# A change to a kernel

A Trainium2 kernel in Tile for eight cores. Each change is traced through the code before it is run; then its result is given, and at the end why.

## The inputs

From the reference program:

~~~python
kernel_name = 'mk_adaln_d1_jaxref_r8_0d9c51'
~~~

The reference program's inputs, by name, type and shape, before any split over the cores:

~~~text
L0_attn_x: bfloat16 [2, 1024, 256]
L0_attn_Wq: bfloat16 [256, 256]
L0_attn_bq: bfloat16 [256]
L0_attn_Wk: bfloat16 [256, 256]
L0_attn_bk: bfloat16 [256]
L0_attn_Wv: bfloat16 [256, 256]
L0_attn_bv: bfloat16 [256]
L0_attn_Wo: bfloat16 [256, 256]
L0_attn_bo: bfloat16 [256]
L0_ffn_gate_w: bfloat16 [32, 256]
L0_ffn_w1: bfloat16 [32, 256, 176]
L0_ffn_w2: bfloat16 [32, 176, 256]
L0_ffn_w3: bfloat16 [32, 256, 176]
L0_ffn_sw1: bfloat16 [256, 352]
L0_ffn_sw2: bfloat16 [352, 256]
L0_ffn_sw3: bfloat16 [256, 352]
L0_c: bfloat16 [2, 256]
L0_wmod: bfloat16 [256, 1536]
~~~

## The kernel

This version passes the check below.

~~~python
import numpy as np
import concourse.bass as bass
import concourse.tile as tile
from concourse import mybir
import ml_dtypes
BF = mybir.dt.bfloat16
F32 = mybir.dt.float32
ACTF = mybir.ActivationFunctionType
ALU = mybir.AluOpType
AX = mybir.AxisListType
GROUPS = [list(range(8))]
NE = 32
NI = 176
CAP = 256.0
TINY = float(np.finfo(np.float32).tiny)
def input_shard_spec():
    ax = ("core_a", "core_b", "hbm")
    return {
        "L0_attn_x": (None, ax, None),
        "L0_attn_Wq": (None, ax),
        "L0_attn_Wk": (None, ax),
        "L0_attn_Wv": (None, ax),
        "L0_attn_bq": (ax,),
        "L0_attn_bk": (ax,),
        "L0_ffn_w1": (ax, None, None),
        "L0_ffn_w3": (ax, None, None),
    }
def _tables():
    bf = ml_dtypes.bfloat16
    ratio = np.float32(2.0 ** (-8.0 / 16))
    slopes = (ratio ** np.arange(1, 17, dtype=np.float32)).astype(np.float32)
    dist = np.arange(1 - 1024, 1, dtype=np.float32)
    auxr = np.zeros((8, 7, 1024), np.float32)
    for g in range(8):
        auxr[g, 0] = 1.0
        for h in range(2):
            v = (np.float32(4.0) * slopes[2 * g + h] * dist).astype(np.float32)
            hi = v.astype(bf).astype(np.float32)
            r = v - hi
            mid = r.astype(bf).astype(np.float32)
            lo = r - mid
            auxr[g, 1 + 3 * h] = hi
            auxr[g, 2 + 3 * h] = mid
            auxr[g, 3 + 3 * h] = lo
    auxl = np.zeros((7, 128), np.float32)
    for h in range(2):
        q0, k0 = 32 * h, 64 + 32 * h
        auxl[0, q0 + 16:q0 + 19] = 1.0
        auxl[0, k0 + 19:k0 + 22] = 1.0
        auxl[1 + 3 * h, q0 + 19] = -1.0
        for i in range(3):
            auxl[1 + 3 * h + i, k0 + 16 + i] = 1.0
    cw = np.zeros((8, 2, 16), np.float32)
    for p in range(8):
        cw[p, 0, 0:8] = np.arange(8) < p
        cw[p, 1, 0:8] = 1.0
        cw[p, 1, 8:16] = np.arange(8) < p
    ident = np.eye(128, dtype=np.float32)
    neg = -30000.0
    mkk = np.tril(np.full((128, 128), neg, np.float32), -1)
    tri = np.triu(np.ones((128, 128), np.float32), 1)
    ones = np.ones((128, 128), np.float32)
    sel = np.zeros((128, 128), np.float32)
    for h in range(2):
        sel[32 * h:32 * h + 16, h] = 1.0
        sel[64 + 32 * h:64 + 32 * h + 16, 2 + h] = 1.0
    mats = np.stack([ident, mkk, ones, tri, sel, mkk.T], axis=1)
    cw = np.ascontiguousarray(np.broadcast_to(cw[:, None], (8, 128, 2, 16)))
    return auxr.astype(bf), auxl.astype(bf), cw, mats.astype(bf)
def kernel(tc, ins, outs):
    nc = tc.nc
    x = ins["L0_attn_x"]
    out = outs[0]
    auxr_np, auxl_np, cw_np, mats_np = _tables()
    auxr_d = nc.inline_tensor(auxr_np, name="auxrtab")
    auxl_d = nc.inline_tensor(auxl_np, name="auxltab")
    cw_d = nc.inline_tensor(cw_np, name="cwtab")
    negi_d = nc.inline_tensor(np.ascontiguousarray(np.broadcast_to(-np.arange(1, 33, dtype=np.float32), (128, 32))), name="negitab")
    mats_d = nc.inline_tensor(mats_np, name="matstab")
    from contextlib import ExitStack
    with ExitStack() as st:
        sb = st.enter_context(tc.sbuf_pool(name="sb", bufs=1))
        wk = st.enter_context(tc.sbuf_pool(name="wk", bufs=2))
        ps = st.enter_context(tc.psum_pool(name="ps", bufs=1))
        BANK = 2048
        def scores_tile(name):
            return ps.tile([128, 1024], F32, name=name, tag="S", bufs=2, offset=0)
        def hidden_tile(name):
            return ps.tile([128, 1024], F32, name=name, tag="hh", bufs=3, offset=0)
        def bank(name, tag, k, bufs=1, dt=F32):
            return ps.tile([128, 512 if dt == F32 else 1024], dt, name=name, tag=tag, bufs=bufs, offset=k * BANK)
        def coll(dst, src, **kw):
            with tc.collective(replica_groups=GROUPS, shared_outs=[dst], sems=1) as cc:
                (r,) = cc.sems
                inc = cc.remote_dma_broadcast_einops(dst, src, remote_sem=r, **kw)
                cc.wait_inc(r, inc, acquire=[dst])
        wz = sb.tile([128, 512], BF, name="wz")
        nc.vector.memset(wz[:], 0.0)
        xo = sb.tile([128, 2, 256], BF, name="xo")
        nc.sync.dma_start(out=xo[:], in_=x.rearrange("b p d -> p b d"))
        c2 = sb.tile([2, 256], BF, name="c2")
        nc.scalar.dma_start(out=c2[:], in_=ins["L0_c"][:, :])
        mats = sb.tile([128, 6, 128], BF, name="mats")
        nc.scalar.dma_start(out=mats[:], in_=mats_d[:, :, :])
        ident, mkk, ones, tri, sel, mkq = [mats[:, i, :] for i in range(6)]
        wmod = sb.tile([128, 2, 1536], BF, name="wmod")
        wmsrc = ins["L0_wmod"].rearrange("(j p) m -> p j m", p=128)
        nc.scalar.dma_start(out=wmod[:, :, 0:512], in_=wmsrc[:, :, 0:512])
        auxl = sb.tile([128, 128], BF, name="auxl")
        nc.vector.memset(auxl[:], 0.0)
        nc.scalar.dma_start(out=auxl[0:7, :], in_=auxl_d[:, :])
        brow = sb.tile([1, 2, 32], BF, name="brow")
        wqkv = sb.tile([128, 3, 2, 32], BF, name="wqkv")
        for i, n in enumerate(["Wq", "Wk", "Wv"]):
            nc.sync.dma_start(out=wqkv[:, i], in_=ins["L0_attn_" + n].rearrange("(j p) m -> p j m", p=128))
        for i, n in enumerate(["bq", "bk"]):
            nc.sync.dma_start(out=brow[:, i, :], in_=ins["L0_attn_" + n].rearrange("(o m) -> o m", o=1))
        w13m = sb.tile([128, 2, 4, 2, NI], BF, name="w13m")
        for wi, n in enumerate(["w1", "w3"]):
            nc.sync.dma_start(out=w13m[:, wi], in_=ins["L0_ffn_" + n].rearrange("e (p j) i -> p e j i", j=2))
        pid = nc.sync.partition_id()
        auxr = sb.tile([128, 1024], BF, name="auxr")
        nc.vector.memset(auxr[:], 0.0)
        nc.sync.dma_start(out=auxr[0:7, :], in_=auxr_d[bass.ds(pid, 1), :, :].rearrange("g p t -> p (g t)"))
        wo = sb.tile([128, 2, 256], BF, name="wo")
        bvc = sb.tile([128, 2], BF, name="bvc")
        bor = sb.tile([1, 256], BF, name="bor")
        gw = sb.tile([32, 256], BF, name="gw")
        cwt = sb.tile([128, 2, 16], F32, name="cwt")
        negi = sb.tile([128, 32], F32, name="negi")
        def load_small(_):
            return [
                nc.sync.dma_start(out=wmod[:, :, 512:1536], in_=wmsrc[:, :, 512:1536]),
                nc.sync.dma_start(out=wo[:], in_=ins["L0_attn_Wo"].rearrange("(j p) m -> p j m", p=128)),
                nc.sync.dma_start(out=bvc[:], in_=ins["L0_attn_bv"].rearrange("(j p) -> p j", p=128)),
                nc.sync.dma_start(out=bor[:], in_=ins["L0_attn_bo"].rearrange("(o m) -> o m", o=1)),
                nc.sync.dma_start(out=gw[:], in_=ins["L0_ffn_gate_w"][:, :]),
                nc.sync.dma_start(out=cwt[:], in_=cw_d[bass.ds(pid, 1), :, :, :].rearrange("g p a k -> p (g a) k")),
                nc.sync.dma_start(out=negi[:], in_=negi_d[:, :]),
            ]
        w13 = [sb.tile([128, 4, 8, 352], BF, name="w13q%d" % q) for q in range(2)]
        w13o = [sb.tile([128, 4, 352], BF, name="w13o%d" % q) for q in range(2)]
        w2s = sb.tile([128, 47, 256], BF, name="w2s")
        sw13 = sb.tile([128, 2, 2, 352], BF, name="sw13")
        w2flat = ins["L0_ffn_w2"].rearrange("e i d -> (e i) d").rearrange("(p c) d -> p c d", c=44)
        def load_shared(_):
            return [nc.sync.dma_start(out=sw13[:, wi], in_=ins["L0_ffn_" + n].rearrange("(p j) i -> p j i", j=2))
                    for wi, n in enumerate(["sw1", "sw3"])] + [
                nc.sync.dma_start(out=w2s[:, 44:46, :], in_=ins["L0_ffn_sw2"][0:256, :].rearrange("(c p) d -> p c d", p=128)),
                nc.sync.dma_start(out=w2s[0:96, 46, :], in_=ins["L0_ffn_sw2"][256:352, :])]
        def load_w2(q):
            return [nc.sync.dma_start(out=w2s[:, 22 * q:22 * q + 22, :], in_=w2flat[:, 22 * q:22 * q + 22, :])]
        def own_w13(q, wi, copy):
            for j in range(2):
                copy(out=w13o[q][:, 2 * wi + j, :].rearrange("p (e k c) -> p e k c", e=4, k=4),
                     in_=w13m[:, wi, :, j, :].rearrange("p e (k c) -> p e k c", k=4)[:, :, :, 22 * q:22 * q + 22])
        def send_w13(q, wi, n=1):
            coll(w13[q][:, 2 * wi:2 * wi + 2 * n], w13o[q][:, 2 * wi:2 * wi + 2 * n], repeat="R p a f -> S p a R f")
        mrk = sb.tile([1, 8], BF, name="mrk")
        def gated(slot, src, loads):
            m = nc.gpsimd.tensor_copy(out=mrk[:, slot:slot + 1], in_=src)
            for fn, i in loads:
                for d in fn(i):
                    tc.add_manual_dep(d.ins, m.ins.name, mybir.DependencyInfo(mybir.DependencyClass.Sync, mybir.DependencyReason.DATA), reason="weights behind the exchange")
        done = {}
        heap = []
        def start(t, gen):
            heap.append([t, len(heap), gen])
        def run():
            waiting = []
            now = 0.0
            while heap or waiting:
                assert heap, [w[0] for w in waiting]
                heap.sort(key=lambda e: (e[0], e[1]))
                t, i, gen = heap.pop(0)
                now = max(now, t)
                try:
                    r = next(gen)
                except StopIteration:
                    r = None
                if isinstance(r, str):
                    if r in done:
                        heap.append([now, i, gen])
                    else:
                        waiting.append((r, i, gen))
                elif r is not None:
                    heap.append([now + r, i, gen])
                for w in [w for w in waiting if w[0] in done]:
                    waiting.remove(w)
                    heap.append([now, w[1], w[2]])
        def half(name, dt=F32, late=False):
            t = bank(name, "ml", 7) if late else bank(name, "m", 5, 3)
            return t[:] if dt == F32 else t[:].bitcast(dt)
        st.enter_context(tc.manual_schedule())
        junk = sb.tile([1, 8], F32, name="junk")
        nc.vector.memset(junk[:], 0.0)
        nc.scalar.activation(junk[:], junk[:], ACTF.Tanh)
        mhalf = sb.tile([128, 8], F32, name="mhalf")
        nc.vector.memset(mhalf[:], -0.5)
        wqp = sb.tile([128, 2, 128], BF, name="wqp")
        nc.vector.memset(wqp[:], 0.0)
        vau, kz = [], []
        for b in range(2):
            v = sb.tile([128, 8, 2, 17], BF, name="vau%d" % b)
            nc.vector.memset(v[:], 1.0)
            vau.append(v)
            kz.append(sb.tile([128, 2, 1024], BF, name="kz%d" % b))
        nc.gpsimd.memset(kz[0][:], 0.0)
        th = sb.tile([2, 256], F32, name="th")
        nc.scalar.activation(th[:], c2[:], ACTF.Tanh, scale=0.5)
        sc = sb.tile([2, 256], BF, name="sc")
        def rstd(dst, var):
            nc.vector.tensor_scalar_add(out=dst, in0=var, scalar1=1e-5)
            nc.gpsimd.tensor_tensor(out=dst, in0=dst, in1=mhalf[:, 0:dst.shape[1]], op=ALU.pow)
        def warm(n):
            pw = half("pw")
            for i in range(n):
                nc.tensor.matmul(pw, lhsT=wz[:, 0:128], rhs=wz[:], start=True, stop=True)
        stt = sb.tile([128, 2, 6], F32, name="stt")
        mv = sb.tile([128, 2, 2], F32, name="mv")
        rs = sb.tile([128, 2], F32, name="rs")
        for b in range(2):
            nc.vector.bn_stats(out=stt[:, b, :], in_=xo[:, b, :])
        for b in range(2):
            nc.vector.bn_aggr(out=mv[:, b, :], in_=stt[:, b, :])
        rstd(rs[:], mv[:, :, 1])
        nc.gpsimd.memset(kz[1][:], 0.0)
        nc.vector.scalar_tensor_tensor(out=th[:], in0=th[:], scalar=1.0, in1=c2[:], op0=ALU.add, op1=ALU.mult)
        nc.vector.tensor_scalar_mul(out=sc[:], in0=th[:], scalar1=0.5)
        xn = sb.tile([128, 2, 256], BF, name="xn")
        for b in range(2):
            nc.vector.tensor_scalar(out=xn[:, b, :], in0=xo[:, b, :], scalar1=mv[:, b, 0:1], scalar2=rs[:, b:b + 1], op0=ALU.subtract, op1=ALU.mult)
        warm(11)
        ptp = half("ptp", BF)
        for j in range(2):
            nc.tensor.transpose(ptp[:, 4 * j:4 * j + 2], sc[:, j * 128:(j + 1) * 128], ident[0:2, 0:2])
        scT = sb.tile([128, 2, 2], BF, name="scT")
        nc.vector.tensor_copy(out=scT[:], in_=ptp[:, 0:8].rearrange("p (j k) -> p j k", j=2)[:, :, 0:2])
        pm1 = half("pm1")
        for k in range(4):
            for j in range(2):
                nc.tensor.matmul(pm1[:, 2 * k:2 * k + 2], lhsT=wmod[:, j, k * 128:(k + 1) * 128], rhs=scT[:, j, :], start=j == 0, stop=j == 1)
        sac = sb.tile([128, 2, 2], F32, name="sac")
        cac = sb.tile([128, 2, 2], F32, name="cac")
        pm1v = pm1[:, 0:8].rearrange("p (k j r) -> p k j r", k=2, j=2)
        nc.vector.tensor_copy(out=sac[:], in_=pm1v[:, 0])
        nc.vector.tensor_scalar_add(out=cac[:], in0=pm1v[:, 1], scalar1=1.0)
        hTall = []
        for b in range(2):
            pt = half("pt", BF)
            hTo = sb.tile([128, 2, 128], BF, name="hTo%d" % b)
            for j in range(2):
                nc.tensor.transpose(pt[:, j * 128:(j + 1) * 128], xn[:, b, j * 128:(j + 1) * 128], ident)
            for j in range(2):
                if (j + b) % 2 == 0:
                    nc.vector.tensor_scalar(out=hTo[:, j, :], in0=pt[:, j * 128:(j + 1) * 128], scalar1=cac[:, j, b:b + 1], scalar2=sac[:, j, b:b + 1], op0=ALU.mult, op1=ALU.add)
                else:
                    nc.scalar.activation(hTo[:, j, :], pt[:, j * 128:(j + 1) * 128], ACTF.Identity, scale=cac[:, j, b:b + 1], bias=sac[:, j, b:b + 1])
            ha = sb.tile([128, 8, 256], BF, name="hTall%d" % b)
            hTall.append((ha, hTo))
        def gather_h(b):
            ha, hTo = hTall[b]
            coll(ha[:], hTo[:].rearrange("p j t -> p (j t)"), repeat="R p f -> S p R f")
        gather_h(0)
        gated(3, hTall[1][1][0:1, 0, 0:1], [(load_small, 0)])
        gather_h(1)
        warm(10)
        for i in range(2):
            nc.vector.tensor_copy(
                out=wqp[:, :, 64 * i:64 * i + 64].rearrange("p j (h r) -> p j h r", h=2)[:, :, :, 0:16],
                in_=wqkv[:, i].rearrange("p j (h r) -> p j h r", h=2))
            nc.vector.tensor_copy(
                out=auxl[0:1, 64 * i:64 * i + 64].rearrange("p (h r) -> p h r", h=2)[:, :, 0:16],
                in_=brow[:, i, :].rearrange("p (h r) -> p h r", h=2))
        scB = sb.tile([128, 2, 2, 128], BF, name="scB")
        gab = sb.tile([128, 2, 2, 256], F32, name="gab")
        sbc = sb.tile([128, 2, 2], F32, name="sbc")
        cbc = sb.tile([128, 2, 2], F32, name="cbc")
        gT = sb.tile([128, 2, 32], BF, name="gT")
        bop = sb.tile([1, 256], BF, name="bop")
        gs = sb.tile([128, 2, 256], F32, name="gs")
        g2 = sb.tile([128, 2, 256], F32, name="g2")
        def gains(gi, off):
            pg = half("pg", late=gi == 1)
            for b in range(2):
                for j in range(2):
                    nc.tensor.matmul(pg[:, b * 256:(b + 1) * 256], lhsT=scB[:, j, b], rhs=wmod[:, j, off:off + 256], start=j == 0, stop=j == 1)
            pgv = pg.rearrange("p (b d) -> p b d", b=2)
            nc.vector.tensor_scalar_mul(out=g2[:], in0=pgv, scalar1=2.0)
            yield 0.8 + 0.8 * gi
            nc.vector.tensor_scalar(out=gs[:], in0=g2[:], scalar1=0.0, scalar2=-0.5, op0=ALU.is_ge, op1=ALU.add)
            yield 0.8 * gi
            nc.vector.scalar_tensor_tensor(out=g2[:], in0=g2[:], scalar=-1.0, in1=g2[:], op0=ALU.mult, op1=ALU.max)
            yield 0.8 * gi
            nc.vector.scalar_tensor_tensor(out=gab[:, gi], in0=g2[:], scalar=0.5, in1=gs[:], op0=ALU.max, op1=ALU.mult)
        def mod2():
            for j in range(2):
                nc.vector.tensor_copy(out=scB[:, j], in_=scT[:, j, :].unsqueeze(2).to_broadcast([128, 2, 128]))
            yield from gains(0, 512)
            yield 1.0
            pm2 = half("pm2")
            for k, off in enumerate([768, 1024]):
                for jd in range(2):
                    for j in range(2):
                        nc.tensor.matmul(pm2[:, (2 * k + jd) * 2:(2 * k + jd) * 2 + 2],
                                         lhsT=wmod[:, j, off:off + 256].rearrange("p (q j) -> p j q", j=2)[:, jd, :],
                                         rhs=scT[:, j, :], start=j == 0, stop=j == 1)
            pm2v = pm2[:, 0:8].rearrange("p (k j r) -> p k j r", k=2, j=2)
            nc.vector.tensor_copy(out=sbc[:], in_=pm2v[:, 0])
            nc.vector.tensor_scalar_add(out=cbc[:], in0=pm2v[:, 1], scalar1=1.0)
            yield 0.8
            pgt = half("pgt", BF)
            for j in range(2):
                nc.tensor.transpose(pgt[:, j * 32:(j + 1) * 32], gw[:, :].rearrange("e (q j) -> e j q", j=2)[:, j, :], ident[0:32, 0:32])
            nc.vector.tensor_copy(out=gT[:], in_=pgt[:, 0:64].rearrange("p (j e) -> p j e", j=2))
            yield 0.8
            pbo = half("pbo")
            for j in range(2):
                nc.tensor.matmul(pbo[0:1, 0:256], lhsT=bvc[:, j:j + 1], rhs=wo[:, j, :], start=j == 0, stop=False)
            nc.tensor.matmul(pbo[0:1, 0:256], lhsT=ones[0:1, 0:1], rhs=bor[:, :], start=False, stop=True)
            nc.vector.tensor_copy(out=bop[:], in_=pbo[0:1, 0:256])
            yield 1.0
        def mod3():
            yield "wg0"
            yield 4.0
            yield from gains(1, 1280)
        ENG = [mybir.EngineType.PE, mybir.EngineType.Activation, mybir.EngineType.DVE]
        qT = [sb.tile([128, 1024], BF, name="qk%d" % b) for b in range(2)]
        kT = kz
        sq = [sb.tile([128, 1024], BF, name="sq%d" % b) for b in range(2)]
        oks = [sb.tile([1, 1], mybir.dt.int32, name="ok%d" % b) for b in range(2)]
        def qkv(b):
            ha = hTall[b][0]
            pqks = []
            for hf in range(2):
                cs = slice(hf * 512, hf * 512 + 512)
                pqk = half("pqk")
                nc.tensor.matmul(pqk, lhsT=auxl[:, :], rhs=auxr[:, cs], start=True, stop=False)
                for j in range(2):
                    nc.tensor.matmul(pqk.rearrange("p (r t) -> p r t", r=4), lhsT=wqp[:, j, :],
                                     rhs=ha[:, 4 * hf:4 * hf + 4, j * 128:(j + 1) * 128], start=False, stop=j == 1)
                nc.vector.tensor_copy(out=qT[b][:, cs], in_=pqk)
                if b == 0:
                    nc.scalar.copy(kT[b][0:32, 0, cs], pqk[64:96, :])
                    pqks.append(pqk)
                yield 0.7
            if b == 0:
                for hf in range(2):
                    cs = slice(hf * 512, hf * 512 + 512)
                    nc.vector.tensor_copy(out=kT[b][32:64, 1, cs], in_=pqks[hf][96:128, :])
            else:
                for h in range(2):
                    nc.gpsimd.tensor_copy(out=kT[b][32 * h:32 * h + 32, h, :], in_=qT[b][64 + 32 * h:96 + 32 * h, :])
            pv = half("pv")
            for t in range(8):
                for j in range(2):
                    nc.tensor.matmul(pv[:, t * 32:(t + 1) * 32], lhsT=ha[:, t, j * 128:(j + 1) * 128], rhs=wqkv[:, 2, j], start=j == 0, stop=j == 1)
            nc.vector.tensor_copy(out=vau[b][:, :, :, 0:16], in_=pv[:, 0:256].rearrange("p (t h r) -> p t h r", t=8, h=2))
            done["qkv%d" % b] = 1
        def scores_ok(b):
            yield "qkv%d" % b
            nc.vector.tensor_tensor(out=sq[b][:], in0=qT[b][:], in1=qT[b][:], op=ALU.mult)
            yield 0.8
            pn = half("pn")
            for t in range(8):
                nc.tensor.matmul(pn[:, t * 4:t * 4 + 4], lhsT=sq[b][:, t * 128:(t + 1) * 128], rhs=sel[:, 0:4], start=True, stop=True)
            mx = sb.tile([128, 2], BF, name="mx%d" % b)
            nc.vector.tensor_reduce(out=mx[:], in_=pn[:, 0:32].rearrange("p (t w h) -> p w t h", w=2, h=2), axis=AX.XY, op=ALU.max)
            yield 0.8
            for w in range(2):
                nc.tensor.matmul(pn[0:1, 128 + w * 128:256 + w * 128], lhsT=mx[:, w:w + 1], rhs=ident, start=True, stop=True)
            m1 = sb.tile([1, 2], F32, name="m1%d" % b)
            nc.vector.tensor_reduce(out=m1[:], in_=pn[0:1, 128:384].rearrange("p (w t) -> p w t", w=2), axis=AX.X, op=ALU.max)
            nc.vector.scalar_tensor_tensor(out=m1[:, 0:1], in0=m1[:, 0:1], scalar=1.0, in1=m1[:, 1:2], op0=ALU.mult, op1=ALU.mult)
            nc.vector.tensor_scalar(out=oks[b][:], in0=m1[:, 0:1], scalar1=57600.0, scalar2=None, op0=ALU.is_le)
            done["ok%d" % b] = 1
        def attend_true_max(b, ctx, pcs):
            sp = scores_tile("sp")
            mcol = wk.tile([128, 8, 128], BF, name="mcol", bufs=1)
            nc.vector.memset(mcol[:], 0.0)
            for h in range(2):
                for qi in range(8):
                    n = (qi + 1) * 128
                    for c0 in range(0, n, 512):
                        w = min(512, n - c0)
                        nc.tensor.matmul(sp[:, c0:c0 + w], lhsT=qT[b][:, qi * 128:(qi + 1) * 128], rhs=kT[b][:, h, c0:c0 + w], start=True, stop=True)
                    nc.vector.tensor_tensor(out=sp[:, n - 128:n], in0=sp[:, n - 128:n], in1=mkq, op=ALU.add)
                    mf = wk.tile([128, 1], F32, name="mf")
                    nc.vector.tensor_reduce(out=mf[:], in_=sp[:, 0:n], axis=AX.X, op=ALU.max)
                    c = 32 * h + 20
                    nc.vector.tensor_copy(out=mcol[:, qi, c:c + 1], in_=mf[:])
                    nc.vector.tensor_tensor(out=mcol[:, qi, c + 1:c + 2], in0=mf[:], in1=mcol[:, qi, c:c + 1], op=ALU.subtract)
            for hf in range(2):
                for t in range(4):
                    nc.tensor.matmul(sp[:, t * 128:(t + 1) * 128], lhsT=mcol[:, 4 * hf + t, :], rhs=ident, start=True, stop=True)
                hs = slice(hf * 512, hf * 512 + 512)
                nc.vector.tensor_tensor(out=qT[b][:, hs], in0=qT[b][:, hs], in1=sp[:, 0:512], op=ALU.subtract)
            cx = wk.tile([64, 1024], BF, name="cx", bufs=1)
            for c in range(2):
                for h in range(2):
                    for ki in range(4 * c + 4):
                        k0 = ki * 128
                        q0 = max(c * 512, k0)
                        n = c * 512 + 512 - q0
                        nc.tensor.matmul(sp[:, 0:n], lhsT=kT[b][:, h, k0:k0 + 128], rhs=qT[b][:, q0:q0 + n], start=True, stop=True)
                        if q0 == k0:
                            nc.vector.tensor_tensor(out=sp[:, 0:128], in0=sp[:, 0:128], in1=mkk, op=ALU.add)
                        p = wk.tile([128, 1024], BF, name="pTs", tag="pT%d" % (7 + ki % 2), bufs=1)
                        nc.scalar.activation(p[:, 0:n], sp[:, 0:n], ACTF.Exp, scale=0.25)
                        nc.tensor.matmul(pcs[32 * h:32 * h + 17, q0 - c * 512:512], lhsT=vau[b][:, ki, h, :], rhs=p[:, 0:n], start=ki == 0, stop=ki == 4 * c + 3)
                    nc.vector.tensor_copy(out=cx[32 * h:32 * h + 17, c * 512:c * 512 + 512], in_=pcs[32 * h:32 * h + 17, :])
            pcx = sp[:].bitcast(BF)
            pcxv = pcx[:, 0:512].rearrange("p (t r) -> p t r", t=8)
            for t in range(8):
                for h in range(2):
                    hs = slice(32 * h, 32 * h + 17)
                    nc.tensor.transpose(pcxv[:, t, 32 * h:32 * h + 17], cx[hs, t * 128:(t + 1) * 128], ident[hs, hs])
            for h in range(2):
                rlf = wk.tile([128, 8], F32, name="rl")
                nc.vector.reciprocal(out=rlf[:], in_=pcxv[:, :, 32 * h + 16])
                nc.vector.tensor_tensor(out=ctx[:, :, 16 * h:16 * h + 16], in0=pcxv[:, :, 32 * h:32 * h + 16],
                                        in1=rlf[:].unsqueeze(2).to_broadcast([128, 8, 16]), op=ALU.mult)
        ctxs = [sb.tile([128, 8, 32], BF, name="ctx%d" % b) for b in range(2)]
        COMBOS = [[(0, 0)], [(0, 1), (0, 7)], [(0, 2), (0, 6)], [(0, 3), (0, 5)], [(0, 4), (1, 4)],
                  [(1, 0)], [(1, 1), (1, 7)], [(1, 2), (1, 6)], [(1, 3), (1, 5)]]
        def attend(b):
            q, ctx = qT[b], ctxs[b]
            yield "qkv%d" % b
            if b:
                yield "exp0"
            pT = {}
            pctx = bank("pctx", "pctx", 4)
            pcv = [pctx[:, 136 * h:136 * h + 136].rearrange("p (t r) -> p t r", t=8) for h in range(2)]
            def scores(ci):
                sp = scores_tile("sp")
                off = 0
                for h, ki in COMBOS[ci]:
                    n = 1024 - ki * 128
                    c0 = 0
                    while c0 < n:
                        w = min(n - c0, 512 - (off + c0) % 512)
                        first = c0 == 0
                        nc.tensor.matmul(sp[:, off + c0:off + c0 + w], lhsT=kT[b][:, h, ki * 128:(ki + 1) * 128],
                                         rhs=q[:, ki * 128 + c0:ki * 128 + c0 + w], start=True, stop=not first)
                        if first:
                            nc.tensor.matmul(sp[:, off:off + 128], lhsT=ident, rhs=mkk, start=False, stop=True)
                        c0 += w
                    off += n
                p = wk.tile([128, 1024], BF, name="pT%d" % ci, tag="pT%d" % ci, bufs=1)
                nc.scalar.activation(p[:, 0:off], sp[:, 0:off], ACTF.Exp, scale=0.25)
                off = 0
                for h, ki in COMBOS[ci]:
                    pT[(h, ki)] = p[:, off:off + 1024 - ki * 128]
                    off += 1024 - ki * 128
            def values(h, q0, q1):
                for qi in range(q0, q1):
                    for kk in range(qi + 1):
                        nc.tensor.matmul(pcv[h][:, qi, :], lhsT=pT[(h, kk)][:, (qi - kk) * 128:(qi - kk + 1) * 128],
                                         rhs=vau[b][:, kk, h, :], start=kk == 0, stop=kk == qi)
                if q1 == 8:
                    rl = wk.tile([128, 8], F32, name="rl")
                    nc.vector.reciprocal(out=rl[:], in_=pcv[h][:, :, 16])
                    nc.vector.tensor_tensor(out=ctx[:, :, 16 * h:16 * h + 16], in0=pcv[h][:, :, 0:16],
                                            in1=rl[:].unsqueeze(2).to_broadcast([128, 8, 16]), op=ALU.mult)
            for ci in range(9):
                scores(ci)
                yield 0.95
                if ci == 6:
                    values(0, 0, 5)
                elif ci == 7:
                    values(0, 5, 8)
            done["exp%d" % b] = 1
            yield 0.5 if b else 1.2
            values(1, 0, 5)
            yield 0.3
            values(1, 5, 8)
            yield "ok%d" % b
            yield 0.3
            okr = nc.values_load(oks[b][0:1, 0:1], engines=ENG)
            with tc.If(okr < 1):
                attend_true_max(b, ctxs[b], pctx)
            done["ctx%d" % b] = 1
        x1 = sb.tile([128, 2, 256], F32, name="x1")
        h2T = [sb.tile([128, 2, 128], BF, name="h2T%d" % b) for b in range(2)]
        wg = [sb.tile([128, 32], F32, name="wg%d" % b) for b in range(2)]
        wrep = [sb.tile([128, 128], BF, name="wrep%d" % b) for b in range(2)]
        cna = [sb.tile([128, 8, 32], BF, name="cna%d" % b) for b in range(2)]
        def mid(b):
            yield "ctx%d" % b
            cr = sb.tile([128, 8, 32], BF, name="cr%d" % b)
            coll(cr[:], ctxs[b][:], rearrange="R p S f -> S p R f")
            if b == 0:
                send_w13(1, 0, 2)
            else:
                done["cr1"] = 1
            yield 2.0
            cT = sb.tile([128, 256], BF, name="cT%d" % b)
            pct = half("pct", BF, late=b == 1)
            for j in range(2):
                nc.tensor.transpose(pct[:, j * 128:(j + 1) * 128], cr[:, 4 * j:4 * j + 4, :].rearrange("p r f -> p (r f)"), ident)
            nc.vector.tensor_copy(out=cT[:], in_=pct[:, 0:256])
            yield 0.7
            po = half("po", late=b == 1)
            nc.tensor.matmul(po[:, 0:256], lhsT=ones[0:1, :], rhs=bop[:, :], start=True, stop=False)
            for j in range(2):
                nc.tensor.matmul(po[:, 0:256], lhsT=cT[:, j * 128:(j + 1) * 128], rhs=wo[:, j, :], start=False, stop=j == 1)
            xx = x1[:, b, :]
            nc.vector.tensor_tensor(out=xx, in0=po[:, 0:256], in1=gab[:, 0, b, :], op=ALU.mult)
            nc.vector.tensor_tensor(out=xx, in0=xx, in1=xo[:, b, :], op=ALU.add)
            stt = sb.tile([128, 6], F32, name="sttb%d" % b)
            mv = sb.tile([128, 2], F32, name="mvb%d" % b)
            rs = sb.tile([128, 1], F32, name="rsb%d" % b)
            nc.vector.bn_stats(out=stt[:], in_=xx)
            nc.vector.bn_aggr(out=mv[:], in_=stt[:])
            rstd(rs[:], mv[:, 1:2])
            yield 1.9
            xn2 = sb.tile([128, 2, 128], BF, name="xn2%d" % b)
            nc.vector.tensor_scalar(out=xn2[:].rearrange("p j q -> p q j"), in0=xx, scalar1=mv[:, 0:1], scalar2=rs[:], op0=ALU.subtract, op1=ALU.mult)
            yield 0.8
            pt2 = half("pt2", BF, late=b == 1)
            for j in range(2):
                nc.tensor.transpose(pt2[:, j * 128:(j + 1) * 128], xn2[:, j, :], ident)
            for j in range(2):
                nc.vector.tensor_scalar(out=h2T[b][:, j, :], in0=pt2[:, j * 128:(j + 1) * 128],
                                        scalar1=cbc[:, j, b:b + 1], scalar2=sbc[:, j, b:b + 1], op0=ALU.mult, op1=ALU.add)
            done["h2T%d" % b] = 1
            yield 0.9
            plg = half("plg", late=b == 1)
            for j in range(2):
                nc.tensor.matmul(plg[:, 0:32], lhsT=h2T[b][:, j, :], rhs=gT[:, j, :], start=j == 0, stop=j == 1)
            ew = sb.tile([128, 32], F32, name="ew%d" % b)
            mk = sb.tile([128, 32], BF, name="mk%d" % b)
            m8 = sb.tile([128, 8], F32, name="m8%d" % b)
            nm = sb.tile([128, 1], F32, name="nm%d" % b)
            ssum = sb.tile([128, 1], F32, name="ssum%d" % b)
            key = sb.tile([128, 32], F32, name="key%d" % b)
            nc.vector.tensor_reduce(out=nm[:], in_=plg[:, 0:32], axis=AX.X, op=ALU.max, negate=True)
            nc.scalar.activation(ew[:], plg[:, 0:32], ACTF.Exp, bias=nm[:], accum_out=ssum[:])
            yield 1.6 * b + 0.1
            nc.vector.reciprocal(out=ssum[:], in_=ssum[:])
            nc.vector.tensor_scalar(out=ew[:], in0=ew[:], scalar1=ssum[:], scalar2=None, op0=ALU.mult)
            nc.vector.scalar_tensor_tensor(out=key[:], in0=ew[:], scalar=TINY, in1=negi[:], op0=ALU.is_lt, op1=ALU.mult)
            nc.vector.tensor_tensor(out=key[:], in0=key[:], in1=ew[:], op=ALU.add)
            nc.vector.max(out=m8[:], in_=key[:])
            nc.vector.tensor_scalar(out=mk[:], in0=key[:], scalar1=m8[:, 5:6], scalar2=None, op0=ALU.is_ge)
            yield 2.0
            pcn = half("pcn", late=b == 1)
            nc.tensor.matmul(pcn[:, 0:32], lhsT=ones, rhs=mk[:], start=True, stop=True)
            nc.tensor.matmul(pcn[:, 32:64], lhsT=tri, rhs=mk[:], start=True, stop=True)
            cnt = sb.tile([128, 32], BF, name="cnt%d" % b)
            bas = sb.tile([128, 32], F32, name="bas%d" % b)
            bas2 = sb.tile([128, 32], F32, name="basl%d" % b)
            nc.vector.tensor_copy(out=cnt[:], in_=pcn[:, 0:32])
            nc.vector.tensor_copy(out=bas2[:], in_=pcn[:, 32:64])
            coll(cna[b][:], cnt[:], repeat="R p f -> S p R f")
            done["cna%d" % b] = 1
            nc.vector.tensor_tensor(out=wg[b][:], in0=ew[:], in1=mk[:], op=ALU.mult)
            yield 2.0 + 0.2 * b
            tmpc = sb.tile([128, 32, 8 + 8 * b], F32, name="tmpc%d" % b)
            for bb in range(b + 1):
                nc.vector.tensor_tensor(out=tmpc[:, :, 8 * bb:8 * bb + 8], in0=cna[bb][:].rearrange("p r e -> p e r"),
                                        in1=cwt[:, b, 8 * bb:8 * bb + 8].unsqueeze(1).to_broadcast([128, 32, 8]), op=ALU.mult)
            yield 0.5
            nc.vector.tensor_reduce(out=bas[:], in_=tmpc[:], axis=AX.X, op=ALU.add)
            yield 0.5
            nc.vector.tensor_tensor(out=bas[:], in0=bas2[:], in1=bas[:], op=ALU.add)
            wgb = sb.tile([128, 32, 4], BF, name="wgb%d" % b)
            nc.vector.scalar_tensor_tensor(out=wgb[:], in0=bas[:].unsqueeze(2).to_broadcast([128, 32, 4]), scalar=CAP, in1=wg[b][:].unsqueeze(2).to_broadcast([128, 32, 4]), op0=ALU.is_lt, op1=ALU.mult)
            yield 1.0
            pwr = half("pwr", late=True)
            nc.tensor.matmul(pwr[:, 0:128], lhsT=wgb[:].rearrange("p e k -> p (e k)"), rhs=ident, start=True, stop=True)
            yield 0.5
            nc.vector.tensor_copy(out=wrep[b][:], in_=pwr[:, 0:128])
            done["wg%d" % b] = 1
        every = sb.tile([128, 2, 8, 256], BF, name="every")
        def experts(b):
            yield "h2T%d" % b
            yield "moe0" if b else "ctx1"
            slots, hid = {}, {}
            st8 = {"n": 0}
            def lhs(wi, j, c):
                if c >= 44:
                    w = min(128, 352 - (c - 44) * 128)
                    return sw13[:, wi, j, (c - 44) * 128:(c - 44) * 128 + w], w
                return w13[c // 22][:, 2 * wi + j].rearrange("p r f -> p (r f)")[:, c % 22:2816:22], 128
            def chunks(g):
                return [44, 45, 46] if g == 0 else list(range(4 * g - 4, 4 * g))
            def l1(g):
                hh = hidden_tile("hh")
                for wi in range(2):
                    for i, c in enumerate(chunks(g)):
                        for j in range(2):
                            lw, w = lhs(wi, j, c)
                            nc.tensor.matmul(hh[0:w, wi * 512 + i * 128:wi * 512 + (i + 1) * 128], lhsT=lw, rhs=h2T[b][:, j, :], start=j == 0, stop=j == 1)
                sl = wk.tile([128, 512], BF, name="silu", bufs=3)
                if g == 0:
                    nc.scalar.activation(sl[:, 0:256], hh[:, 0:256], ACTF.Silu)
                    nc.scalar.activation(sl[0:96, 256:384], hh[0:96, 256:384], ACTF.Silu)
                else:
                    nc.scalar.activation(sl[:], hh[:, 0:512], ACTF.Silu)
                slots[g] = (hh, sl)
            def gate(g):
                hh, sl = slots.pop(g)
                hw = wk.tile([128, 512], BF, name="hw", bufs=12)
                hid[g] = hw
                if g == 0:
                    nc.vector.tensor_tensor(out=hw[:, 0:256], in0=hh[:, 512:768], in1=sl[:, 0:256], op=ALU.mult)
                    nc.vector.tensor_tensor(out=hw[0:96, 256:384], in0=hh[0:96, 768:896], in1=sl[0:96, 256:384], op=ALU.mult)
                else:
                    nc.vector.tensor_tensor(out=hw[:], in0=hh[:, 512:1024], in1=sl[:], op=ALU.mult)
            def route(g):
                hv = hid[g][:].rearrange("p (c t) -> p c t", c=4)
                nc.vector.tensor_tensor(out=hv, in0=hv, in1=wrep[b][:].unsqueeze(1).to_broadcast([128, 4, 128]), op=ALU.mult)
            def l2(g):
                hw = hid.pop(g)
                for i, c in enumerate(chunks(g)):
                    w = 96 if c == 46 else 128
                    nc.tensor.matmul(y[:, 0:256], lhsT=hw[0:w, i * 128:(i + 1) * 128], rhs=w2s[0:w, c, :], start=st8["n"] == 0, stop=st8["n"] == 46)
                    st8["n"] += 1
            LAG = 4
            y = None
            known = False
            routed = 1
            for n in range(12 + LAG):
                if n < 12:
                    l1(n)
                if n >= LAG and not known:
                    yield "wg%d" % b
                    known = True
                if 0 < n < 13:
                    gate(n - 1)
                if known:
                    for _ in range(2):
                        if routed < min(n, 12):
                            route(routed)
                            routed += 1
                if n > LAG:
                    if y is None:
                        yield "y0" if b else "ctx1"
                        y = bank("y", "y", 6)
                    l2(n - LAG - 1)
                if n == 11:
                    done["moe%d" % b] = 1
                yield 1.58 if LAG < n < 12 else 1.1 if n < 12 else 0.55
            l2(11)
            assert st8["n"] == 47
            yield 0.3
            yo = wk.tile([128, 256], F32, name="yo")
            ob = wk.tile([128, 256], BF, name="ob")
            nc.vector.tensor_tensor(out=yo[:], in0=y[:, 0:256], in1=gab[:, 1, b, :], op=ALU.mult)
            nc.vector.tensor_tensor(out=ob[:], in0=yo[:], in1=x1[:, b, :], op=ALU.add)
            done["y%d" % b] = 1
            coll(every[:, b], ob[:], repeat="R p f -> S p R f")
            ov = out[b].rearrange("(r p) d -> p r d", p=128)
            nc.sync.dma_start(out=ov[:, 0:4], in_=every[:, b, 0:4, :])
            (nc.scalar if b else nc.sync).dma_start(out=ov[:, 4:8], in_=every[:, b, 4:8, :])
        def w_first():
            for wi in range(2):
                own_w13(0, wi, nc.vector.tensor_copy)
            send_w13(0, 0, 2)
            gated(0, hTall[1][0][0:1, 0, 0:1], [(load_shared, 0), (load_w2, 0)])
            yield 7.0
            for wi in range(2):
                own_w13(1, wi, nc.gpsimd.tensor_copy)
            yield "cna0"
            gated(2, cna[0][0:1, 0, 0:1], [(load_w2, 1)])
        start(18.9, qkv(0))
        start(22.3, attend(0))
        start(18.0, w_first())
        start(23.0, scores_ok(0))
        start(23.6, qkv(1))
        start(26.6, scores_ok(1))
        start(25.0, attend(1))
        start(27.0, mod2())
        start(33.5, mod3())
        start(28.0, mid(0))
        start(30.0, mid(1))
        start(30.0, experts(0))
        start(30.0, experts(1))
        run()
~~~

## The check

Each version is built for the chip and then run in the instruction-level simulator with its race detector on. The run must end, and the outputs must be finite and agree with the reference within bounds. A version can fail by a data race, a semaphore race, a deadlock, NaN or inf, wrong values, a read of memory that it has not written, or a refusal by the build. The simulator fills memory that was never written with NaN and refuses most reads of bytes that still belong to an earlier tile. Tile gives a tile its slot at its first write; tiles of one tag take their slots in the order in which the code first writes them, while other ready work may be reordered; a deadlock over slots is found when the kernel is built.

## Change 1, to the kernel above

~~~diff
--- before.py
+++ after.py
@@ -149,7 +149,8 @@
                 nc.sync.dma_start(out=w2s[:, 44:46, :], in_=ins["L0_ffn_sw2"][0:256, :].rearrange("(c p) d -> p c d", p=128)),
                 nc.sync.dma_start(out=w2s[0:96, 46, :], in_=ins["L0_ffn_sw2"][256:352, :])]
         def load_w2(q):
-            return [nc.sync.dma_start(out=w2s[:, 22 * q:22 * q + 22, :], in_=w2flat[:, 22 * q:22 * q + 22, :])]
+            c = slice(0, 11) if q == 0 else slice(11, 44)
+            return [nc.sync.dma_start(out=w2s[:, c, :], in_=w2flat[:, c, :])]
         def own_w13(q, wi, copy):
             for j in range(2):
                 copy(out=w13o[q][:, 2 * wi + j, :].rearrange("p (e k c) -> p e k c", e=4, k=4),
@@ -423,6 +424,8 @@
         ctxs = [sb.tile([128, 8, 32], BF, name="ctx%d" % b) for b in range(2)]
         COMBOS = [[(0, 0)], [(0, 1), (0, 7)], [(0, 2), (0, 6)], [(0, 3), (0, 5)], [(0, 4), (1, 4)],
                   [(1, 0)], [(1, 1), (1, 7)], [(1, 2), (1, 6)], [(1, 3), (1, 5)]]
+        VALUES = [[(0, 0)], [(0, 1), (0, 7)], [(0, 2), (0, 6)], [(0, 3), (0, 5)], [(0, 4)],
+                  [(1, 0), (1, 4)], [(1, 1), (1, 7)], [(1, 2), (1, 6)], [(1, 3), (1, 5)]]
         def attend(b):
             q, ctx = qT[b], ctxs[b]
             yield "qkv%d" % b
@@ -452,30 +455,34 @@
                 for h, ki in COMBOS[ci]:
                     pT[(h, ki)] = p[:, off:off + 1024 - ki * 128]
                     off += 1024 - ki * 128
-            def values(h, q0, q1):
-                for qi in range(q0, q1):
-                    for kk in range(qi + 1):
-                        nc.tensor.matmul(pcv[h][:, qi, :], lhsT=pT[(h, kk)][:, (qi - kk) * 128:(qi - kk + 1) * 128],
-                                         rhs=vau[b][:, kk, h, :], start=kk == 0, stop=kk == qi)
-                if q1 == 8:
-                    rl = wk.tile([128, 8], F32, name="rl")
-                    nc.vector.reciprocal(out=rl[:], in_=pcv[h][:, :, 16])
-                    nc.vector.tensor_tensor(out=ctx[:, :, 16 * h:16 * h + 16], in0=pcv[h][:, :, 0:16],
-                                            in1=rl[:].unsqueeze(2).to_broadcast([128, 8, 16]), op=ALU.mult)
+            left = [[ki + 1 for ki in range(8)] for _ in range(2)]
+            def values(h, ki):
+                for qi in range(ki, 8):
+                    left[h][qi] -= 1
+                    nc.tensor.matmul(pcv[h][:, qi, :], lhsT=pT[(h, ki)][:, (qi - ki) * 128:(qi - ki + 1) * 128],
+                                     rhs=vau[b][:, ki, h, :], start=False, stop=not any(map(sum, left)))
+            def normalize(h):
+                rl = wk.tile([128, 8], F32, name="rl")
+                nc.vector.reciprocal(out=rl[:], in_=pcv[h][:, :, 16])
+                nc.vector.tensor_tensor(out=ctx[:, :, 16 * h:16 * h + 16], in0=pcv[h][:, :, 0:16],
+                                        in1=rl[:].unsqueeze(2).to_broadcast([128, 8, 16]), op=ALU.mult)
+            nc.tensor.matmul(pctx[:, 0:272], lhsT=wz[:, 0:128], rhs=wz[:, 0:272], start=True, stop=False)
             for ci in range(9):
                 scores(ci)
                 yield 0.95
-                if ci == 6:
-                    values(0, 0, 5)
-                elif ci == 7:
-                    values(0, 5, 8)
+                if ci > 1:
+                    for h, ki in VALUES[ci - 2]:
+                        values(h, ki)
+                    if ci == 7:
+                        normalize(0)
             done["exp%d" % b] = 1
-            yield 0.5 if b else 1.2
-            values(1, 0, 5)
-            yield 0.3
-            values(1, 5, 8)
+            for ci in (7, 8):
+                yield 0.1 if b else 0.95
+                for h, ki in VALUES[ci]:
+                    values(h, ki)
+            normalize(1)
             yield "ok%d" % b
-            yield 0.3
+            yield 0.1 if b else 0.7
             okr = nc.values_load(oks[b][0:1, 0:1], engines=ENG)
             with tc.If(okr < 1):
                 attend_true_max(b, ctxs[b], pctx)
@@ -493,7 +500,7 @@
                 send_w13(1, 0, 2)
             else:
                 done["cr1"] = 1
-            yield 2.0
+            yield 2.6
             cT = sb.tile([128, 256], BF, name="cT%d" % b)
             pct = half("pct", BF, late=b == 1)
             for j in range(2):
@@ -569,7 +576,6 @@
             yield 1.0
             pwr = half("pwr", late=True)
             nc.tensor.matmul(pwr[:, 0:128], lhsT=wgb[:].rearrange("p e k -> p (e k)"), rhs=ident, start=True, stop=True)
-            yield 0.5
             nc.vector.tensor_copy(out=wrep[b][:], in_=pwr[:, 0:128])
             done["wg%d" % b] = 1
         every = sb.tile([128, 2, 8, 256], BF, name="every")
@@ -664,14 +670,14 @@
                 own_w13(1, wi, nc.gpsimd.tensor_copy)
             yield "cna0"
             gated(2, cna[0][0:1, 0, 0:1], [(load_w2, 1)])
-        start(18.9, qkv(0))
-        start(22.3, attend(0))
+        start(18.4, qkv(0))
+        start(20.6, attend(0))
         start(18.0, w_first())
-        start(23.0, scores_ok(0))
-        start(23.6, qkv(1))
-        start(26.6, scores_ok(1))
+        start(26.0, scores_ok(0))
+        start(23.8, qkv(1))
+        start(29.0, scores_ok(1))
         start(25.0, attend(1))
-        start(27.0, mod2())
+        start(28.0, mod2())
         start(33.5, mod3())
         start(28.0, mid(0))
         start(30.0, mid(1))
~~~

### Trace

1. The diff, hunk by hunk.
 - `load_w2`: the two `w2s` loads become columns 0:11 and 11:44, formerly 0:22 and 22:44.
 - `VALUES`: a new Python list of (head, key tile) pairs, naming tiles of tags `pT0`..`pT8`.
 - `values`: now accumulates by key tile into `pctx` (PSUM bank 4, tag `pctx`, bufs 1) with `start=False`. A new zero matmul on `pctx[:, 0:272]` stands before the loop, `normalize` is split off, and the yields change.
 - `mid`: one yield goes from 2.0 to 2.6, and the yield between the `pwr` matmul and its copy is gone.
 - The start times of `qkv(0)`, `attend(0)`, `scores_ok(0)`, `qkv(1)`, `scores_ok(1)` and `mod2` move.

2. `load_w2`. `w2flat` has c = 44, so 0:11 and 11:44 are in range on both sides and together cover columns 0..43; 44..46 stay with `load_shared`. `l2` reads `w2s[0:w, c, :]` after both loads in code order: `load_w2, 1` is issued after `cna0`, and `l2` runs only after `wg0`. This closes.

3. Coverage of `VALUES`. Head 0 has ki 0, 1, 7, 2, 6, 3, 5, 4 and head 1 has 0, 4, 1, 7, 2, 6, 3, 5, each once. At ci = 2 `VALUES[0]` reads `pT[(0,0)]`, written by `scores(0)`. At ci = 7 `VALUES[5]` reads (1,0) and (1,4), from combos 5 and 4. At ci = 8 `VALUES[6]` runs, and the tail runs 7 and 8. Every `pT` exists before it is read. `normalize(0)` at ci = 7 follows `VALUES[4]` at ci = 6, which completes head 0. This closes.

4. Accumulation bits. Two heads of 8 × 17 columns occupy 0..271, exactly the width of the zero matmul. Its `start=True` clears the bank's bits, writes zeros to 128 partitions and sets the bits of those columns. Every later `start=False` matmul therefore adds. The Trainium skill's PSUM page says that a matmul without `first_mm` adds where the bit is set, so one opener per bank is sound.

5. Reading an open group. `left` reaches zero in both heads only at the last matmul of `VALUES[8]`, so `normalize(0)` reads before any `stop=True`. The same PSUM page allows a synchronised read of a partial sum, and the columns read are already final. Tile serializes the vector read and PE writes in one bank. `wz[:, 0:272]` is within 512 columns and was memset at the start. No fault here.

6. Times in `run()`. `qkv(0)` starts at 18.4 and sets `qkv0` at 19.8. `attend(0)` starts at 20.6; nine trips of 0.95 set `exp0` at T = 29.15. `scores_ok(0)` sets `ok0` at 27.6, and `scores_ok(1)` sets `ok1` at 30.6. `mod2` from 28.0 writes `bop` at 31.4, before `mid(0)` reads it at about 35. Writers precede readers in code order.

7. When does `attend(1)` first write its `pctx` tile? Before the change the first write was `values(0, 0, 5)` at ci = 6, after seven yields, about T + 6.65. Now `nc.tensor.matmul(pctx[:, 0:272], ...)` stands before the ci loop, directly after `if b: yield "exp0"`.
 At T `attend(0)` executes `done["exp0"] = 1` and then `yield 0.1 if b else 0.95`, so it returns at T + 0.95. The same pass through `run()` moves `attend(1)` from `waiting` to the heap at `now` = T. `attend(1)` is hence resumed first and issues its zero matmul at T.

8. What remains of the tile of `attend(0)` at that point? Still to be issued are `VALUES[7]` at T + 0.95, `VALUES[8]` and `normalize(1)` at T + 1.9, then `attend_true_max(b, ctxs[b], pctx)` inside `tc.If` at T + 2.6. All of them access the first `pctx` tile. The tag has one slot: `bank("pctx", "pctx", 4)` with `bufs=1`.
 The second tile's first write must get that slot, which is freed only after every access to the first tile. On the PE stream the zero matmul precedes `VALUES[7]`. With the order kept, it waits for matmuls behind it: a cycle.

9. Could reordering break the cycle? The first write could be deferred while the ready `VALUES[7]`, `VALUES[8]` and the If go ahead. `VALUES[0]` of `attend(1)` is issued at T + 2.85, behind the If at T + 2.6, so deferral would give a legal schedule. But the block is under `st.enter_context(tc.manual_schedule())`, and the generators with their times exist to fix the issue order by hand. The code guards the comparable one-slot tile: `yield "y0" if b else "ctx1"` stands before `y = bank("y", "y", 6)`, so y of batch 1 is not written until y of batch 0 has been read. No equivalent wait on `ctx0` stands before the new matmul. The inner rule of `manual_schedule` is not printed; its name and these guards favour a kept order.

10. The `pT` tags, one slot each. `attend(1)` writes `pT0` at T and `pT7` at about T + 6.65. `attend(0)` last reads `pT0` at ci = 2, and the last reads of `pT7` by `attend(0)` and its If are issued by T + 2.6, so these slots are free in code order. This closes; only `pctx` was moved ahead of its predecessor's last use.

11. Remaining moved times. `exp1` falls at 37.7 and `ctx1` at 38.0. `experts(0)` then writes `hh` tiles at 38.0, 39.1 and 40.2; the third slot covers banks 4 and 5. `mid(0)` issues `plg` at 38.65 and `pcn` at 40.75, while the third `hh` waits for `gate(2)` at 41.3. Is `pcn` forced into bank 5? Tag `m` has three slots, banks 5, 6 and 7, and `y` does not take bank 6 until after `wg0`. Another bank may be free; slot choice is not shown, so this stays a lesser doubt. Dropping the yield before `nc.vector.tensor_copy(out=wrep[b][:], ...)` shortens the life of an `ml` tile.

12. Weighing. Sums, bits, indices and loads hold. The leading fault is the early first write of the second `pctx` tile, in front of the PE matmuls that must finish before its only slot is free. With order kept it fails on every schedule and would be met at build as a slot deadlock. The remaining chance of passing rests on deferral of that one matmul. The forecast is a deadlock.

Verdict before the run: it deadlocks (chance of passing: 24 in 100).

### Result

The version deadlocked.

~~~text
concourse.bass_interp.DeadlockException: Deadlock detected!
Tile pctx_518 (needed by I-519, InstMatmult from kernel.py::469) is waiting for a slot of tag 'pctx' (without tag= or offset=, a tile's tag is its name) of pool 'ps' (bufs=1); all of that tag's slots are held by pctx_326.
If the tiles on a line above must be live at the same time, raise bufs= for their tag or give some of them another tag.
If tiles on the same bytes must be live at the same time, give one of them other bytes, for example with offset= or a larger ring window.
Core 0, ins I-521, InstMatmult from kernel.py::446 deadlocked waiting for instruction I-519, InstMatmult from kernel.py::469 to start in instruction I-521
Core 0, ins I-522, InstMatmult from kernel.py::449 deadlocked waiting for instruction I-521, InstMatmult from kernel.py::446 to start in instruction I-522
Core 0, ins I-523, InstMatmult from kernel.py::446 deadlocked waiting for instruction I-522, InstMatmult from kernel.py::449 to start in instruction I-523
Core 0, ins I-523, InstMatmult from kernel.py::446 deadlocked waiting for instruction I-521, InstMatmult from kernel.py::446 to start in instruction I-523
Core 0, ins I-525, InstActivation from kernel.py::453 deadlocked waiting for instruction I-521, InstMatmult from kernel.py::446 to complete in instruction I-525
Core 0, ins I-525, InstActivation from kernel.py::453 deadlocked waiting for instruction I-523, InstMatmult from kernel.py::446 to complete in instruction I-525
Core 0, ins I-525, InstActivation from kernel.py::453 deadlocked waiting for instruction I-522, InstMatmult from kernel.py::449 to complete in instruction I-525
Core 0, ins I-527, InstMatmult from kernel.py::367 deadlocked waiting for instruction I-523, InstMatmult from kernel.py::446 to start in instruction I-527
Core 0, ins I-528, InstMatmult from kernel.py::367 deadlocked waiting for instruction I-527, InstMatmult from kernel.py::367 to start in instruction I-528
[cut]
~~~

## Trying a fix

Steps 7 and 8 found it. I-519 at kernel.py::469 is the opener of `attend(1)`, needing `pctx_518`, while `pctx_326` of `attend(0)` holds the `bufs=1` slot; I-521 and I-522 queue behind it. The opener must follow `ctx0`, just before `VALUES[0]`. The message is cut.

~~~diff
--- before.py
+++ after.py
@@ -467,8 +467,11 @@
                 nc.vector.tensor_tensor(out=ctx[:, :, 16 * h:16 * h + 16], in0=pcv[h][:, :, 0:16],
                                         in1=rl[:].unsqueeze(2).to_broadcast([128, 8, 16]), op=ALU.mult)
-            nc.tensor.matmul(pctx[:, 0:272], lhsT=wz[:, 0:128], rhs=wz[:, 0:272], start=True, stop=False)
             for ci in range(9):
                 scores(ci)
                 yield 0.95
+                if ci == 2:
+                    if b:
+                        yield "ctx0"
+                    nc.tensor.matmul(pctx[:, 0:272], lhsT=wz[:, 0:128], rhs=wz[:, 0:272], start=True, stop=False)
                 if ci > 1:
                     for h, ki in VALUES[ci - 2]:
~~~

The opener of `attend(1)` moves to T + 2.85, behind the If at T + 2.6, and the wait on `ctx0` holds it there by rule. Both openers still precede every accumulation. Remaining risks are the read of `pctx` while its group is open, and `pcn` of batch 0 following the third `hh` tile. If tag `m` goes round its three banks in order, `pcn` is its 23rd tile and takes bank 6, clear of `hh`. A pass is expected. Chance of passing: 82 in 100.

The patched version stopped with an error in the simulator.

~~~text
concourse.bass_interp.WorkerFailure: Worker process crashed during simulation: 1 (exit code 1), 2 (exit code 1), 3 (exit code 1), 4 (exit code 1), 5 (exit code 1), 6 (exit code 1), 7 (exit code 1), 8 (exit code 1)
Worker 1 raised RuntimeError: Attempt to read from psum tensor pctx_326 but that data is in the middle of an accumulation group.
(The other workers' errors are in this exception's `raised`, and on stderr.)
~~~

### A second try, on top of the first

The deadlock is gone, and an error that it hid now shows. `pctx_326` is the tile of `attend(0)`. Its opener has `start=True, stop=False`, and every product has `stop=not any(map(sum, left))`, which turns true only when both heads are finished, in `VALUES[8]`. Yet `normalize(0)` reads the tile at `ci == 7`, with most of head 1 still to come: likely the refused read. Step 5 let it pass on the chip's rule, but the simulator asks for a closed group. The repair tried here reads after that stop. A stop at the end of head 0 would not do, since the products of `VALUES[5]` also come before the read, and head 1 would have to go on after it. So both heads are normalized after the tail.

~~~diff
--- before.py
+++ after.py
@@ -477,6 +477,4 @@
                     for h, ki in VALUES[ci - 2]:
                         values(h, ki)
-                    if ci == 7:
-                        normalize(0)
             done["exp%d" % b] = 1
             for ci in (7, 8):
@@ -484,5 +482,6 @@
                 for h, ki in VALUES[ci]:
                     values(h, ki)
-            normalize(1)
+            for h in range(2):
+                normalize(h)
             yield "ok%d" % b
             yield 0.1 if b else 0.7
~~~

Both reads now follow the last product, whose `stop=True` ends the group. That product writes only 17 columns; the printed `scores` shows that a narrower stop suffices, since its mask product stops 128 columns of a first piece of up to 512, and `Exp` reads them all. The two `rl` tiles fit `bufs=2`, and `ctx` is still complete before `ctx0`. What remains is the bank that `pcn` takes beside the third `hh` tile. Chance of passing: 80 in 100.

The patched version passed the check.

The run confirms both edits together; the first alone did not pass, the second alone was not run, and the patched version was not run on a chip. The patch cures the deadlock by changing the issue order. The second edit answers a refusal of the simulator, and gives up the early normalization of head 0, which the hardware's rule allows. The second cause's "would not do" was not tested: a stop for head 0 with its read ahead of `VALUES[5]` was never tried.

## Why change 1 failed

By the check's text a tile takes its slot at its first write, and `bufs=1` gives tag `pctx` one slot. Before the change the first write of `attend(1)` was `values(0, 0, 5)` at `ci == 6`, at T + 6.65, behind the If of `attend(0)` at T + 1.8. Only that distance protected it; no `yield "ctx0"` did.

The first try's run showed a second rule: the simulator refuses a read of PSUM data in the middle of an accumulation group. The change opened one group over both heads and closed it with the last product of head 1, but read head 0 before that. Before the change each query tile of each head had its own `start=kk == 0, stop=kk == qi`, so head 0's groups were closed before its read. The Trainium skill's PSUM page allows a synchronised read of a partial sum on hardware, so this second rule is the simulator's.

On a chip. The build stops while the instructions are being ordered, so no program exists and nothing reaches a chip.

The trace in hindsight. The forecast was right about the deadlock, by its real cause. Steps 7 and 8 decided it: 0.95 + 0.95 + 0.7 gives 2.6, and 20.6 + 9 × 0.95 gives 29.15.

Step 9 rested on the unprinted rule of `manual_schedule`; the result shows that the opener was not deferred past the matmuls behind it.

Step 5 saw that head 0 is read before any `stop=True` and found no fault, on the hardware's rule. The check's simulator is stricter, and refused a read of the tile once the deadlock was out of the way.

Step 11 left a lesser doubt over banks 5 to 7 between `hh` and tag `m`. The patched version leaves those tiles and their times alone, and passed. The new wait moves nothing in the hand-set times either, since `ctx0` is set at T + 2.6 and `attend(1)` reaches the wait at T + 2.85.

To carry over. When an opening write such as a zeroing matmul is moved earlier on a tile that takes over an earlier tile's slot, compare its place in the hand-set issue order with the last access to that earlier tile, accesses inside a following `tc.If` included. When one opener merges several accumulation groups, also check, for this simulator, that every read of the tile comes after the `stop=True` that now closes them all.
